# A change to a kernel

A Trainium2 kernel in raw Bass. Each change is traced through the code before it is run; then its result is given, and at the end why.

## The inputs

The reference program's inputs, by name, type and shape:

~~~text
L0_attn_x: float32 [8, 512, 128]
L0_attn_Wg: float32 [128, 128]
L0_attn_bg: float32 [128]
L0_attn_Wi: float32 [128, 128]
L0_attn_bi: float32 [128]
L0_attn_A: float32 [128]
L0_attn_Bp: float32 [128]
L0_attn_Cp: float32 [128]
L0_attn_Dp: float32 [128]
L0_attn_gamma: float32 [128]
L0_attn_beta: float32 [128]
L0_attn_Wfg: float32 [128, 128]
L0_attn_bfg: float32 [128]
L0_attn_Wfu: float32 [128, 128]
L0_attn_bfu: float32 [128]
L0_attn_Wfd: float32 [128, 128]
L0_attn_bfd: float32 [128]
L0_attn_Wo: float32 [128, 128]
L0_attn_bo: float32 [128]
L0_ffn_Wg: float32 [128, 12]
L0_ffn_Wup: float32 [12, 128, 512]
L0_ffn_bup: float32 [12, 512]
L0_ffn_Wdown: float32 [12, 512, 128]
L0_ffn_bdown: float32 [12, 128]
~~~

## The kernel

This version passes the check below. Parts that the changes do not touch are left out, as marked.

~~~python
from contextlib import ExitStack
import concourse.bass as bass
from concourse import mybir
F32 = mybir.dt.float32
BF16 = mybir.dt.bfloat16
F16 = mybir.dt.float16
U32 = mybir.dt.uint32
I32 = mybir.dt.int32
ALU = mybir.AluOpType
ACT = mybir.ActivationFunctionType
AX = mybir.AxisListType
P = 128
D = 128
HID = 512
C = HID // P
E = 12
EX = E + 1
K = 3
T = 4096
NH = 2
NT = T // P // NH
NQ = NT // 4
NTL = (K * NT * P + E * (P - 1)) // P
NG = (NTL + 3) // 4
GA = -((E * (P - 1) - K * NT * P * 3 // 4) // P) // 4
# ... lines 26 to 32 stand in the diff
NYS = 6
NROW = 7
RSQRT_SEED = float(0x5F3759DF)
R2, R1, R0 = 0.375145406, -3.335914569, 5.001549558
COUNTS = "worked out on the chip from counts of at most a half's tokens"
NPH = 4
TILES = [(n, n % 2, k) for n in range(NPH) for k in range(NTL)]
NI = len(TILES)
def size(g):
    return min(4, NTL - 4 * g)
# ... lines 43 to 74 left out
]
TABLES_A = [("V", "A0", 0), ("V", "A1", 1), ("V", "A2", 2)]
# ... lines 77 to 85 stand in the diff
        for x in engines:
            slots[x][i].append((kind, h, q, p))
    def tables(a, b, h, p):
        for engines, kind, at in TABLES_A:
            put(engines, a + at, kind, h, 0, p)
        for engines, kind, at in TABLES_B:
# ... lines 92 to 94 left out
    for engines, kind, q in FIRST:
        put(engines, -1, kind, 0, q, 0)
    for engines, kind, at in BIAS:
        put(engines, at, kind, 0, 0, 0)
    for q in range(NQ):
        for engines, kind, at in ROUTE:
            put(engines, ROUTE_AT[q] + at, kind, 1, q, 0)
    tables(*TABLES_AT[0], 1, 0)
    for n in (1, 2):
        h = n - 1
        for q in range(NQ):
            put("G", NTL * n + max(0, CHAIN[-1][2][NQ - 1] - NTL), "Y", h, q, 0)
        for q in range(NQ):
            for engines, kind, at in CHAIN:
                put(engines, NTL * n + at[q], kind, h, q, 1)
        tables(*(NTL * n + at for at in TABLES_AT[n]), h, 1)
# ... lines 111 to 116 stand in the diff
READ = {("A2", 1): 2, ("A3", 0): 3, ("A5", 1): 2}
def downs(i):
    return [i - 2, i - 1, i] if i == NI - 1 else [i - 2] if i >= 2 else []
def next_group(i):
    n, _, k = TILES[i]
    if k == (2 if n else 3):
# ... lines 123 to 128 stand in the diff
def firsts(i):
    n, _, k = TILES[i]
# ... lines 131 to 135 left out
def ring():
    used, last = {}, {}
    free, now, n = [0] * 4, -1, 0
    def take(step, count):
        nonlocal n
        for u in range(count):
            b = min(range(4), key=lambda x: (free[x], (x - n) % 4))
            used.setdefault(step, []).append((4 + b, last.get(b)))
            last[b] = (step, u)
            free[b] = now + READ.get((step[0], u), 1)
            n = b + 1
    take(("B", 0, 0, 0), 1)
    for i in range(-1, NI):
        now = i
        if i >= 0:
            for n0, j in firsts(i)[0] + firsts(i)[1]:
                take(("X", NG * n0, j, 0), 1)
# ... lines 153 to 159 stand in the diff
    def __init__(self, sem):
        self.sem, self.n = sem, 0
    def on(self, i):
        i.then_inc(self.sem, 1)
        self.n += 1
        return self.n
def macaron_kernel(nc, a, out):
    with ExitStack() as ctx:
        def sb(name, shape, dt=F32):
            return ctx.enter_context(nc.sbuf_tensor(name, shape, dt))
        def sem(name):
            return ctx.enter_context(nc.semaphore(name))
        psum = [ctx.enter_context(nc.psum_tensor(f"ps{i}", [P, 512], F32)) for i in range(8)]
# ... lines 173 to 176 left out
        yk = nc.dram_tensor("yk", [K * NT * P, D], F32, kind="Internal").ap()
        WU = [sb(f"WU{i}", [P, HID]) for i in range(NW)]
        WD = sb("WD", [P, E, HID])
        BU = sb("BU", [P, E * C])
        BD = sb("BD", [P, E * D])
        X = sb("X", [P, NH * NT, D])
        XN = [sb(f"XN{h}", [P, NT, DX[h]]) for h in range(NH)]
# ... lines 184 to 188 left out
        ident = sb("ident", [P, P])
        LT = sb("LT", [P, P], BF16)
        ones = sb("ones", [P, P], BF16)
        ioei, ioe = sb("ioei", [P, EX], I32), sb("ioe", [P, EX])
        capi, cap = sb("capi", [P, EX], I32), sb("cap", [P, EX])
# ... lines 194 to 199 stand in the diff
        st16, mv16 = sb("st16", [P, NT, 6]), sb("mv16", [P, NT, 2])
        v16, nr16, na16, nb16 = (sb(n, [P, NT]) for n in ("v16", "nr16", "na16", "nb16"))
# ... lines 202 to 205 left out
        PI, PM = sb("PI", [P, NT, K], I32), sb("PM", [P, NT, K], I32)
        PF, TF = sb("PF", [P, NT, K]), sb("TF", [P, NT, K])
        SG = sb("SG", [P, NTL], U32)
# ... lines 209 to 215 stand in the diff
        bor = [sb(f"bor{i}", [1, D]) for i in range(3)]
        bob = [sb(f"bob{i}", [1, D], BF16) for i in range(3)]
        BO3 = sb("BO3", [3, D], BF16)
        wfdT, wfo = sb("wfdT", [P, D]), sb("wfo", [P, D])
        sT, tg, ag = ([sb(f"{n}{c}", [P, 512]) for c in range(NQ)] for n in ("sT", "tg", "ag"))
# ... lines 221 to 232 left out
        V = [sb(f"V{h}", [P, NT, 8]) for h in range(NH)]
        dV, eV = sb("dV", [P, NT, K]), sb("eV", [P, NT, K])
        sV, rV = sb("sV", [P, NT]), sb("rV", [P, NT])
        WK = [sb(f"WK{h}", [P, NT, K]) for h in range(NH)]
        SX = [sb(f"SX{h}", [P, K, NT], U32) for h in range(NH)]
        RC = [sb(f"RC{h}", [P, 2, E]) for h in range(NH)]
        cnt, nte, end, base, dlt = (sb(n, [P, EX]) for n in ("cnt", "nte", "end", "base", "dlt"))
# ... lines 240 to 243 left out
        ei, RF, RR = sb("ei", [P, NTL]), sb("RF", [1, NTL]), sb("RR", [1, NTL])
        EF = [sb(f"EF{n}", [P, NTL]) for n in range(NPH)]
# ... lines 246 to 265 stand in the diff
        s_xn, s_tp, s_te, s_lg, s_m, s_ct, s_sx, s_taba, s_tab, s_dV, s_eV, s_sy, s_ep = (sem(n) for n in (
            "s_xn", "s_tp", "s_te", "s_lg", "s_m", "s_ct", "s_sx", "s_taba", "s_tab", "s_dV", "s_eV", "s_sy", "s_ep"))
        s_l0, s_xd, s_xn0, s_m0, s_ct0, s_sl0, s_end, s_tab0, s_tf, s_oh, s_ot, s_to, s_inv, s_sg = (sem(n) for n in (
            "s_l0", "s_xd", "s_xn0", "s_m0", "s_ct0", "s_sl0", "s_end", "s_tab0", "s_tf", "s_oh", "s_ot", "s_to", "s_inv",
            "s_sg"))
        s_x0, s_x1 = ([sem(f"{n}{j}") for j in range(4)] for n in ("s_x0", "s_x1"))
        s_xp0, s_xh0 = sem("s_xp0"), sem("s_xh0")
        s_xg = [sem(f"s_xg{i}") for i in range(NXL)]
        s_sc = [[sem(f"s_sc{h}{x}") for x in "ab"] for h in range(NH)]
        s_pad = [sem(f"s_pad{h}") for h in range(NH)]
        s_w = [sem(f"s_w{i}") for i in range(NW)]
        s_xl = [sem(f"s_xl{i}") for i in range(NXL)]
        s_xp, s_xh, s_row, s_up, s_h, s_dn, s_Y = (sem(n) for n in (
            "s_xp", "s_xh", "s_row", "s_up", "s_h", "s_dn", "s_Y"))
        s_ys, s_yk = ([sem(f"{n}{i}") for i in range(NYS)] for n in ("s_ys", "s_yk"))
        s_yg = [sem(f"s_yg{t}") for t in range(NT)]
        s_cb = [sem(f"s_cb{q}") for q in range(NQ)]
        s_l1, s_l2, s_n1, s_t1, s_e1, s_g2, s_i2, s_a2, s_c1, s_du, s_c2, s_t3, s_l3, s_n3 = (sem(n) for n in (
# ... lines 284 to 291 stand in the diff
        WDf = WD[:, :, :].rearrange("p e n -> p (e n)")
        def drained(use):
            (kind, h, q, p), u = use
            r, c = 4 * (2 * p + h) + q + 1, 4 * h + q + 1
            return {"T": (s_te, r), "L": (s_m, r), "K": (s_sx, r - NQ), "KB": (s_sl0, 1), "I": (s_sg, 1), "A1": (s_e1, c), "A2": ((s_a2, c), (s_c1, 2 * c - 1))[u % 2],
                    "A3": (s_n3, c), "A4": (s_e4, c), "A5": ((s_a5, s_u5)[u % 2], c), "A7": (s_X, c), "W0": (s_wt, 1), "W1": (s_wb, 2),
                    "X": (s_xh, h - h // NG) if h % NG else (s_xh0, 4 * (h // NG) + q + 1), "B": (s_bu, 1)}[kind]
# ... lines 299 to 306 left out
        def stored(m):
            if m < 3 * NG:
                return s_ys[m % NYS], 16 * (m // NYS + 1)
            return s_yk[m % NYS], 16 * sum(size(x % NG) for x in range(3 * NG, m + 1) if x % NYS == m % NYS)
# ... lines 311 to 316 left out
        def _(e):
            w_at, pad_at = {}, {}
            def load_x(q):
                e.dma_start(X[:, 4 * q:4 * q + 4, :], xv[:, 4 * q:4 * q + 4, :]).then_inc(s_x[q], 16)
            load_x(0)
            e.dma_start(wgate[:], a["ffn_Wg"]).then_inc(s_wg, 16)
# ... lines 323 to 329 stand in the diff
            e.dma_start(BD[:], a["ffn_bdown"].rearrange("(o e) d -> o (e d)", o=1).to_broadcast([P, E * D])
                        ).then_inc(s_bd, 16)
            e.wait_ge(s_cst, 1)
            e.dma_start(xn0[0:1, :], pad[0:1, 0:D]).then_inc(s_xn0, 16)
            for q in range(NQ):
                e.wait_ge(*((s_xd, q + 1) if q < NQ - 1 else (s_xn, 1)))
                e.dma_start(xn0[1:1 + NT * P, :].rearrange("(t p) d -> p t d", p=P)[:, 4 * q:4 * q + 4, :],
                            XN[0][:, 4 * q:4 * q + 4, 0:D]).then_inc(s_xn0, 16)
            for q in range(NQ, NH * NQ):
                load_x(q)
            for n in vec:
                e.dma_start(vec[n][:], a["attn_" + n].rearrange("(p o) -> p o", o=1)).then_inc(s_v, 16)
            for n in wat:
                e.dma_start(wat[n][:], a["attn_" + n]).then_inc(s_v, 16)
            e.wait_ge(s_cst, 1)
            for h in range(NH):
                e.dma_start(xs[h][E * CAP:ROWS, :], pad[:, 0:DX[h]]).then_inc(s_pad[h], 16)
# ... lines 347 to 359 left out
            def load_rows(m):
                n, g = m // NG, m % NG
                h = n % 2
                e.wait_ge(*tables_of(n, g))
                at = table(e, eR[n], g, ROWS - P)
                if g == 0:
                    e.wait_ge(*scattered(h, 0, n))
                if g == GA:
                    e.wait_ge(*scattered(h, NQ - 1, n))
                    e.wait_ge(s_pad[h], 16 * (1 + E * ((n + 1) // 2)))
                if m >= NXL:
                    e.wait_ge(s_xp, m - NXL + 1)
                if m >= 3 * NG + NXL:
                    e.wait_ge(s_row, g - NXL + 1)
                for j in range(size(g)):
                    e.dma_start(xl[m % NXL][:, j, 0:DX[h]], xs[h][bass.ds(at[j], P), :]
                                ).then_inc(s_xl[m % NXL] if g else s_x1[j], 16)
            def pads(h, x, p):
                n = 2 * p + h
                if x % 2 == 0:
                    e.wait_ge(s_ep, n)
                    _, at = nc.values_load_multi_w_load_instructions(
# ... lines 382 to 385 left out
                if p and h:
                    e.wait_ge(s_xp, NG * (h + 1))
                for j in (0, 1):
                    e.dma_start(xs[h][bass.ds(pad_at[2 * (x % 2) + j], P), :], pad[:, 0:DX[h]]).then_inc(s_pad[h], 16)
            def bias3():
# ... lines 391 to 396 stand in the diff
                    for t in range(NT):
                        e.wait_ge(s_yg[t], 16 * K)
                e.wait_ge(s_Y, NTL * n + 4 * g + size(g))
                e.dma_start(ys[n % 2].rearrange("(j p) d -> p j d", p=P)[:, 4 * g:4 * g + size(g), :],
                            Ys[m % NYS][:, 0:size(g), :]).then_inc(s_ys[m % NYS], 16)
            def store(g, a=0, b=4):
                e.dma_start(ov[:, 4 * g + a:4 * g + b, :], X[:, 4 * g + a:4 * g + b, :]).then_inc(s_out, 16)
            for i in range(4):
                load_w(i)
            for i, (n, h, k) in enumerate(TILES):
# ... lines 407 to 411 left out
                for q in range(2):
                    if n == 3 and k == FINAL_AT[4 * q + 3] + 4:
# ... lines 414 to 433 stand in the diff
            store(4)
            e.wait_ge(s_fin, 4)
            store(5)
            e.wait_ge(s_fe, 2)
            store(6)
            e.wait_ge(s_fin, 5)
            store(7)
            e.wait_ge(s_fin, 6)
            store(3, 0, 3)
            e.wait_ge(s_fin, 7)
            store(3, 3, 4)
            e.wait_ge(s_out, 16 * (NH * NQ + 1))
        @block.gpsimd
        def _(e):
# ... lines 448 to 450 left out
            e.affine_select(out=ident[:], in_=ident[:], compare_op=ALU.not_equal, fill=1.0, base=0, pattern=[[-1, P]],
                            channel_multiplier=1).then_inc(s_id, 1)
# ... lines 453 to 459 left out
            e.iota(toki[:], [[P, NT]], base=0, channel_multiplier=1).then_inc(s_iota, 1)
            po.on(e.memset(LT[:], 1.0))
            e.wait_ge(s_pool, po.n)
            po.on(e.affine_select(out=LT[:], in_=LT[:], compare_op=ALU.is_gt, fill=0.0, base=0, pattern=[[1, P]],
# ... lines 464 to 469 stand in the diff
                ge0[:], iotl[0:1, 0:4].rearrange("p (i o) -> p i o", o=1).to_broadcast([1, 4, E]),
                end[0:1, 0:E].rearrange("p (o e) -> p o e", o=1).to_broadcast([1, 4, E]), ALU.subtract))
# ... lines 472 to 538 left out
            for i in range(NTL, NI):
                for kind, h, q, p in SLOTS["G"][i]:
# ... lines 541 to 543 left out
                    elif kind == "Y":
                        for t in range(4 * q, 4 * q + 4):
# ... lines 546 to 552 stand in the diff
                scatter_y(3 * NTL + x)
            while got < K * NT:
# ... lines 555 to 557 left out
        def _(e):
            wd_at = {}
            def bank(step, u=0):
                b, before = USED[step][u]
                if before:
                    e.wait_ge(*drained(before))
                return psum[b]
            def turn4(ps, src):
                for j in range(4):
                    i = e.transpose(ps[:, j * P:(j + 1) * P], src[j], ident[:])
# ... lines 568 to 573 stand in the diff
                    e.wait_ge(*((s_xd, r) if r < NQ else (s_xn, r - 3)))
                    turn4(bank(step), xrq).then_inc(s_tp, 1)
                elif kind == "L":
                    e.wait_ge(s_te, r)
                    lg = bank(step)
# ... lines 579 to 581 left out
                elif kind == "KB":
# ... lines 583 to 588 left out
                    e.matmul(ct[:, NT * E:(NT + 1) * E], ones[:], MC16[:, :, NT - 1], start=True, stop=True,
                             skip_group_check=True).then_inc(s_ct0, 1)
# ... lines 591 to 599 left out
                elif kind == "K":
# ... lines 601 to 606 left out
                    e.matmul(ct[:, 4 * E:5 * E], ones[:], MC[q][:, :, 3], start=True, stop=True,
                             skip_group_check=True).then_inc(s_ct, 1)
# ... lines 609 to 621 left out
                elif kind == "A5":
                    e.wait_ge(s_e4, c)
                    e.matmul(bank(step)[:], wat["Wfg"][:], sT[q][:], start=True, stop=True).then_inc(s_g5, 1)
                    e.matmul(bank(step, 1)[:], wat["Wfu"][:], sT[q][:], start=True, stop=True).then_inc(s_i5, 1)
                elif kind == "W0":
                    e.transpose(bank(step)[:, 0:D], wat["Wfd"][:], ident[:]).then_inc(s_wp, 1)
                elif kind == "W1":
# ... lines 629 to 631 left out
                    e.matmul(wo[0:1, D:2 * D], vec["bfd"][:, 0:1], wat["Wo"][:], start=True, stop=True,
                             skip_group_check=True).then_inc(s_wo, 1)
                elif kind == "A7":
                    e.wait_ge(s_u5, c)
                    e.wait_ge(s_wb, 2)
                    e.wait_ge(s_b3, 48)
                    po = bank(step)
                    e.matmul(po[:, :].rearrange("p (t d) -> p t d", d=D), ones[0:3, :],
                             BO3[:, :].rearrange("p (o d) -> p o d", o=1).to_broadcast([3, 4, D]), start=True, stop=True)
                    for j in range(4):
# ... lines 642 to 647 stand in the diff
                e.wait_ge(*landed(m))
                for j in range(size(g)):
                    i = e.transpose(ps[:, j * P:(j + 1) * P], xl[m % NXL][:, j, 0:D], ident[:])
# ... lines 651 to 654 left out
            def turn_first(n, j):
# ... lines 656 to 658 left out
                e.transpose(ps[:, 0:P], xl[m % NXL][:, j, 0:D], ident[:]).then_inc(s_xp0 if j < 3 else s_xp, 1)
# ... lines 660 to 666 left out
            def up(i):
                n, h, k = TILES[i]
                m, j = NG * n + k // 4, k % 4
                e.wait_ge(s_w[i % NW], 16 * (i // NW + 1))
                e.wait_ge(*((s_xh, m - n) if k >= 4 else (s_xh0, 4 * n + j + 1)))
                if i >= 2:
# ... lines 673 to 679 stand in the diff
                r = wd_at.pop((NG * n + k // 4, k % 4))
                e.wait_ge(s_h, i + 1)
                if i >= 2:
                    e.wait_ge(s_Y, i - 1)
                for c in range(C):
                    x = e.matmul(YB[i % 2][:, 0:D], hT[i % 3][:, c * P:(c + 1) * P], WDf[:, bass.ds(r + c * P, P)],
# ... lines 686 to 692 stand in the diff
            warm(26)
            for step in SLOTS["P"][-1]:
# ... lines 695 to 698 left out
            e.wait_ge(s_wdn, 16 * E)
            e.wait_ge(s_v, 16 * (len(vec) + len(wat)))
            for i in range(NI):
# ... lines 702 to 708 left out
                if next_group(i) is not None and next_group(i) % NG:
                    turn_x(next_group(i))
                for step in SLOTS["P"][i]:
# ... lines 712 to 730 stand in the diff
                if kind == "T":
                    e.wait_ge(s_tp, r)
                    e.activation(sT[q][:], ps[0][:], ACT.Copy).then_inc(s_te, 1)
# ... lines 734 to 754 left out
                elif kind == "A1":
                    e.wait_ge(s_t1, c)
                    e.activation(sT[q][:], ps[0][:], ACT.Copy).then_inc(s_e1, 1)
                elif kind in ("A2", "A5"):
# ... lines 759 to 764 stand in the diff
                elif kind == "C2":
                    e.wait_ge(s_c1, 2 * c)
                    e.activation(ag[q][:], tg[q][:], ACT.Copy, scale=cD[:, 0:1]).then_inc(s_du, 1)
# ... lines 768 to 777 left out
                elif kind == "W0":
                    e.wait_ge(s_wp, 1)
                    e.activation(wfdT[:], ps[0][:, 0:D], ACT.Copy).then_inc(s_wt, 1)
                elif kind == "W1":
                    e.wait_ge(s_wo, 1)
                    e.wait_ge(s_wb, 1)
                    e.activation(wfo[:], ps[0][:, 0:D], ACT.Copy, scale=0.5).then_inc(s_wb, 1)
# ... lines 785 to 789 left out
                elif kind == "Z":
                    n = 2 * p + h
                    e.wait_ge(s_dV, n + 1)
                    e.activation(eV[:], dV[:], ACT.Exp).then_inc(s_eV, 1)
                    e.activation(gl[:], gl[:], ACT.Gelu)
            def turn_x(m):
                n, g = m // NG, m % NG
                w = size(g) * P
                e.wait_ge(*tables_of(n, g))
# ... lines 799 to 808 stand in the diff
                    e.wait_ge(*tables_of(n, 0))
# ... lines 810 to 819 stand in the diff
                b = b_at.pop((NG * n + k // 4, k % 4))
                e.wait_ge(s_up, i + 1)
                if i >= 3:
                    e.wait_ge(s_dn, i - 2)
# ... lines 824 to 828 left out
            e.activation(BU[:], psum[USED[("B", 0, 0, 0)][0][0]][:, 0:E * C], ACT.Copy).then_inc(s_bu, 1)
# ... lines 830 to 832 left out
            for i in range(NI):
# ... lines 834 to 841 left out
                if k == 2 and n:
                    m = NG * n - 1
                    e.wait_ge(s_Y, NTL * n)
                    e.dma_start(ys[(n - 1) % 2].rearrange("(j p) d -> p j d", p=P)[:, 4 * (NG - 1):NTL, :],
                                Ys[m % NYS][:, 0:size(NG - 1), :]).then_inc(s_ys[m % NYS], 16)
                if next_group(i) is not None and next_group(i) % NG:
                    turn_x(next_group(i))
# ... lines 849 to 864 stand in the diff
            dv = Tick(s_dv)
            bd_at = {}
            def stat(q, j, src):
                dv.on(e.bn_stats(st6[q][:, j, :], src))
# ... lines 869 to 904 left out
            def combine2(h, t):
# ... lines 906 to 919 left out
                stat(q, t % 4, X[:, NT * h + t, :])
                e.wait_ge(*((s_cb[q], h + 1) if t % 4 else (s_dv, dv.n - 1)))
# ... lines 922 to 927 stand in the diff
                ps = [psum[b] for b, _ in USED.get(step, [])]
                if kind == "N":
                    if p == 0:
                        e.wait_ge(s_x[g], 16)
# ... lines 932 to 937 left out
                elif kind == "L":
                    lg = ps[0]
# ... lines 940 to 960 left out
                    if h:
# ... lines 962 to 967 stand in the diff
                    e.wait_ge(s_ct, r - NQ)
# ... lines 969 to 997 left out
                    dv.on(e.tensor_tensor_scan(sT[q][:], vec["A"][:, 0:1].to_broadcast([P, 512]), tg[q][:], 0.0,
                                               ALU.mult, ALU.add))
                elif kind == "C3":
                    e.wait_ge(s_du, c)
                    e.wait_ge(s_dv, dv.n)
                    e.scalar_tensor_tensor(sT[q][:], sT[q][:], cB[:, 0:1], ag[q][:], ALU.mult, ALU.add).then_inc(s_c2, 1)
# ... lines 1004 to 1010 left out
                elif kind == "U5":
# ... lines 1012 to 1016 left out
                    e.scalar_tensor_tensor(tg[q][:], tg[q][:], 1.0, ag[q][:], ALU.add, ALU.mult).then_inc(s_u5, 1)
                elif kind == "A7":
                    e.wait_ge(s_p7, c)
# ... lines 1020 to 1026 stand in the diff
                    for n in range(3):
                        e.tensor_copy(bob[n][:], bor[n][:]).then_inc(s_bp, 1)
                        e.wait_ge(s_bp, 2 * n + 1)
                        if n < 2:
# ... lines 1031 to 1036 stand in the diff
                    e.tensor_scalar(cD[:], vec["Dp"][:], 0.5, None, ALU.mult)
                    dv.on(e.tensor_tensor(bc[:], vec["Bp"][:], vec["Cp"][:], ALU.mult))
                    e.wait_ge(s_dv, dv.n)
                    e.tensor_scalar(cB[:], bc[:], 0.5, None, ALU.mult).then_inc(s_ac, 1)
                elif kind in ("F0", "F1", "F2", "F3"):
                    combine(2, 4 * q + int(kind[1]))
                    if kind == "F3":
                        e.tensor_copy(gl[:], one[:, 0:1]).then_inc(s_fin, 1)
# ... lines 1045 to 1153 left out
            def first():
# ... lines 1155 to 1182 left out
                for q in range(NQ):
                    lg = psum[USED[("L", 0, q, 0)][0][0]]
# ... lines 1185 to 1274 left out
            def turn_x(m):
# ... lines 1276 to 1278 left out
                if n == 3:
                    if g:
                        e.wait_ge(*landed(m))
# ... lines 1282 to 1299 stand in the diff
                m = NG * n + k // 4
                if k % 4 == 0 and m >= NYS:
                    e.wait_ge(*stored(m - NYS))
                e.tensor_tensor(Ys[m % NYS][:, k % 4, :], YB[i % 2][:, 0:D], BD[:, bass.ds(bd_at.pop((m, k % 4)), D)],
# ... lines 1304 to 1309 stand in the diff
            dv.on(e.memset(run4[:], 1.0))
# ... lines 1311 to 1315 left out
            e.memset(pad[:, DX[1] - 1:DX[1]], OUTSIDE).then_inc(s_cst, 1)
            e.wait_ge(s_iota, 1)
            e.tensor_copy(XN[1][:, :, DX[1] - 1], ytki[:])
            e.tensor_copy(ioe[:], ioei[:])
# ... lines 1320 to 1325 stand in the diff
            dv.on(e.tensor_copy(iotl[:], iotli[:]))
            first()
            e.wait_ge(s_bd, 16)
            turn_x(0)
            for i in range(NI):
# ... lines 1331 to 1334 left out
                for step in SLOTS["V"][i]:
# ... lines 1336 to 1352 stand in the diff
                    if t == 14:
                        e.wait_ge(s_dv, dv.n)
                    e.tensor_copy(gl[:], one[:, 0:1]).then_inc(s_fin, 1)
# ... lines 1356 to 1376 left out
~~~

## The check

Each version is built for the chip and then run in the instruction-level simulator with its race detector on. The run must end, and the outputs must be finite and agree with the reference within bounds. A version can fail by a data race, a semaphore race, a deadlock, NaN or inf, wrong values, a read of memory that it has not written, or a refusal by the build. The simulator fills memory that was never written with NaN and refuses most reads of bytes that still belong to an earlier tile.

## Change 1, to the kernel above

~~~diff
--- before.py
+++ after.py
@@ -26,7 +26,7 @@
 NA = 4 * GA
 CAP = NT * P + P
 ROWS = E * CAP + P
-DX = (D, D + 4)
+DX = (D, D + 7)
 OUTSIDE = 1.0e5
 NW = 6
 NXL = 3
@@ -77,9 +77,15 @@
 TABLES_B = [("V", "Z0", 0), ("A", "Z", 1), ("V", "Z1", 1), ("V", "Z2", 2), ("V", "Z3", 3), ("V", "Y0", 4), ("V", "Y1", 5),
             ("V", "Y2", 6), ("V", "Y3", 7)]
 TABLES_AT = ((34, 38), (48, 62), (50, 64))
-FETCHED = tuple(min(K * NT, 6 + (13 * k) // 25) for k in range(NTL))
-FINAL_AT = tuple(next((k + 8 for k in range(NTL - 8) if FETCHED[k] >= K * (t + 1)), NTL) for t in range(NT))
+GO = NG - 3
+NO = NTL - 4 * GO
+FETCHED = tuple(min(K * NT, 6 + (3 * k) // 5) for k in range(4 * GO))
+FINAL_AT = tuple(next((k + 12 + k // 15 for k in range(42) if FETCHED[k] >= K * (t + 1)), NTL) for t in range(NT))
 LATE = tuple(t for t in range(NT) if FINAL_AT[t] == NTL)
+HOTS = [("A", "OA", 45, 0), ("V", "OV", 46, 0), ("A", "OA", 49, 1), ("V", "OV", 50, 1), ("A", "OA", 51, 2),
+        ("V", "OV", 52, 2)]
+HOTS += [("V", "H", min(4 * GO + x + 2, NTL - 1), x) for x in range(NO)]
+HOTS += [("P", "H", min(4 * GO + x + 3, NTL - 1), x) for x in range(NO)]
 def schedule():
     slots = {x: {i: [] for i in range(-1, NI)} for x in "PAVGS"}
     def put(engines, i, kind, h, q, p):
@@ -111,6 +117,8 @@
     for t in range(NT):
         if t not in LATE:
             put("V", NTL * 3 + FINAL_AT[t], f"F{t % 4}", 0, t // 4, 1)
+    for engines, kind, at, x in HOTS:
+        put(engines, NTL * 3 + at, kind, 1, x, 2)
     return slots
 SLOTS = schedule()
 RING = {"T": 1, "L": 1, "K": 1, "KB": 1, "I": 1, "A1": 1, "A2": 2, "A3": 1, "A4": 1, "A5": 2, "A7": 1, "W0": 1, "W1": 1}
@@ -123,6 +131,8 @@
         return NG * n + 1
     if k == 1 and n:
         return NG * n
+    if n == 3 and k >= 4 * GO:
+        return {4 * GO: NG * n + NG - 2, 4 * GO + 2: NG * n + NG - 1}.get(k)
     if k and k % 4 == 0 and k // 4 + 1 < NG:
         return NG * n + k // 4 + 1
     return None
@@ -153,7 +163,8 @@
             if next_group(i) is not None and next_group(i) % NG:
                 take(("X", next_group(i), 0, 0), 1)
         for step in SLOTS["P"][i]:
-            take(step, RING[step[0]])
+            if step[0] != "H":
+                take(step, RING[step[0]])
     return used, last
 USED, LAST = ring()
 class Tick:
@@ -194,6 +205,9 @@
         ioci, ioc = sb("ioci", [P, NT], I32), sb("ioc", [P, NT])
         iotli, iotl = sb("iotli", [P, NTL], I32), sb("iotl", [P, NTL])
         toki, ytki = sb("toki", [P, NT], I32), sb("ytki", [P, NT], I32)
+        io5, qoff, tb = sb("io5", [P, 512]), sb("qoff", [P, NQ]), sb("tb", [P, NO, NQ])
+        dl, em, eqo = sb("dl", [P, NO, K]), sb("em", [P, NO, 2]), sb("eqo", [P, NO, 2])
+        wr, sl, rl = (sb(n, [P, NO]) for n in ("wr", "sl", "rl"))
         iopi, iop = sb("iopi", [P, P], I32), sb("iop", [P, P], F16)
         iotpi, iotp = sb("iotpi", [P, NTL], I32), sb("iotp", [P, NTL], F16)
         tok = sb("tok", [P, NT])
@@ -209,7 +223,7 @@
         ge0, EFf, ei0 = sb("ge0", [1, 4, E]), sb("EFf", [1, 4]), sb("ei0", [1, 4])
         eF = sb("eF", [1, 4], U32)
         EFp, eip = sb("EFp", [1, NTL]), sb("eip", [1, NTL])
-        gl = sb("gl", [P, 1])
+        gl, go = sb("gl", [P, 1]), sb("go", [P, 1])
         one = sb("one", [P, EX])
         pad = sb("pad", [P, DX[1]])
         bur = sb("bur", [E * C, P])
@@ -246,20 +260,23 @@
         eB, eD, eW, eR = ([sb(f"{x}{n}", [1, NTL], U32) for n in range(NPH)] for x in ("eB", "eD", "eW", "eR"))
         eP = [sb(f"eP{n}", [1, E], U32) for n in range(NPH)]
         xl = [sb(f"xl{i}", [P, 4, DX[1]]) for i in range(NXL)]
-        xT = [sb(f"xT{i}", [P, 512]) for i in range(2)]
+        xT = [sb(f"xT{i}", [P, 512]) for i in range(3)]
         hT = [sb(f"hT{i}", [P, HID]) for i in range(3)]
         Ys = [sb(f"Ys{i}", [P, 4, D]) for i in range(NYS)]
         eq, dk = sb("eq", [P, 4, 2]), sb("dk", [P, 4])
         row = [sb(f"row{i}", [P, 4], U32) for i in range(NROW)]
         YG = sb("YG", [P, NT, K, D])
-        YL = WD[:, :, :].rearrange("p e n -> p (e n)").rearrange("p (t k d) -> p t k d", k=K, d=D)
+        YLW = WD[:, :, :].rearrange("p e n -> p (e n)").rearrange("p (t k d) -> p t k d", k=K, d=D)
+        YL = [XN[h][:, :, :].rearrange("p t d -> p (t d)")[:, 0:4 * K * D].rearrange("p (t k d) -> p t k d", k=K, d=D)
+              for h in range(NH)] + [YLW[:, 0:4], YLW[:, 4:8]]
+        HOT = [sT, tg, ag]
         hot = YG[:, :, :, :].rearrange("p t k d -> p (t k d)").bitcast(F16)
         PO = hot[:, 0:NT * K * P].rearrange("p (t k r) -> p t k r", k=K, r=P)
         TO = hot[:, NT * K * P:NT * K * (P + NTL)].rearrange("p (t k i) -> p t k i", k=K, i=NTL)
         TE = hot[:, NT * K * (P + NTL):NT * K * (P + 2 * NTL)].rearrange("p (t k i) -> p t k i", k=K, i=NTL)
         s_x = [sem(f"s_x{i}") for i in range(NH * NQ)]
-        s_wg, s_v, s_bur, s_bor, s_b3, s_wdn, s_bd = (sem(n) for n in (
-            "s_wg", "s_v", "s_bur", "s_bor", "s_b3", "s_wdn", "s_bd"))
+        s_wg, s_v, s_bur, s_b3, s_wdn, s_bd = (sem(n) for n in (
+            "s_wg", "s_v", "s_bur", "s_b3", "s_wdn", "s_bd"))
         s_dv, s_pool = sem("s_dv"), sem("s_pool")
         s_iota, s_id, s_lt, s_cst, s_bp, s_ac, s_but, s_bu = (sem(n) for n in (
             "s_iota", "s_id", "s_lt", "s_cst", "s_bp", "s_ac", "s_but", "s_bu"))
@@ -284,8 +301,8 @@
             "s_l1", "s_l2", "s_n1", "s_t1", "s_e1", "s_g2", "s_i2", "s_a2", "s_c1", "s_du", "s_c2", "s_t3", "s_l3", "s_n3"))
         s_t4, s_e4, s_g5, s_i5, s_a5, s_u5, s_wp, s_wt, s_wo, s_wb, s_p7, s_X = (sem(n) for n in (
             "s_t4", "s_e4", "s_g5", "s_i5", "s_a5", "s_u5", "s_wp", "s_wt", "s_wo", "s_wb", "s_p7", "s_X"))
-        s_fin, s_out, s_fs, s_fp, s_fe = (sem(n) for n in ("s_fin", "s_out", "s_fs", "s_fp", "s_fe"))
-        s_fy = [sem(f"s_fy{q}") for q in range(NQ)]
+        s_fin, s_out, s_fs, s_fp, s_fe, s_zk, s_ol, s_oe, s_ho, s_hd = (sem(n) for n in (
+            "s_fin", "s_out", "s_fs", "s_fp", "s_fe", "s_zk", "s_ol", "s_oe", "s_ho", "s_hd"))
         xv = a["x"].rearrange("b s d -> (b s) d").rearrange("(t p) d -> p t d", p=P)
         ov = out.rearrange("b s d -> (b s) d").rearrange("(t p) d -> p t d", p=P)
         wup = a["ffn_Wup"].rearrange("e p n -> (e p) n")
@@ -323,7 +340,7 @@
             for q in range(1, NQ):
                 load_x(q)
             e.dma_start(bur[:], a["ffn_bup"].rearrange("e (c d) -> (e c) d", d=P)).then_inc(s_bur, 16)
-            e.dma_start(bor[0][:], a["attn_bo"].rearrange("(o d) -> o d", o=1)).then_inc(s_bor, 16)
+            e.dma_start(bor[0][:], a["attn_bo"].rearrange("(o d) -> o d", o=1)).then_inc(s_bur, 16)
             for x in range(E):
                 e.dma_start(WD[:, x, :].rearrange("p (c d) -> p c d", d=D),
                             a["ffn_Wdown"][x].rearrange("(c p) d -> p c d", p=P)).then_inc(s_wdn, 16)
@@ -391,6 +408,11 @@
                 for n in range(3):
                     e.wait_ge(s_bp, 2 * n + 1)
                     e.dma_start(BO3[n:n + 1, :], bob[n][:]).then_inc(s_b3, 16)
+            def zero_yk(x):
+                if x == 0:
+                    e.wait_ge(s_iota, 2)
+                e.dma_start(yk.rearrange("(p t k) d -> p t k d", t=NT, k=K)[:, 4 * (x // K):4 * (x // K) + 4, x % K, :],
+                            ag[NQ - 1][:].rearrange("p (t d) -> p t d", d=D)).then_inc(s_zk, 16)
             def store_y(m):
                 n, g = m // NG, m % NG
                 if n == 2 and g == 0:
@@ -414,20 +436,25 @@
                         e.wait_ge(s_fin, q + 1)
                         store(q)
                 m = NG * n + k // 4
-                if n and k % 4 == 0 and k // 4 + 2 < NG:
+                if n == 0 and k % 2 == 0 and 12 <= k < 12 + 2 * NQ * K:
+                    zero_yk((k - 12) // 2)
+                if n and k % 4 == 0 and k // 4 + 2 < NG - (n == 3):
                     load_rows(m + 2)
+                if n == 3 and k == 4 * (GO - 1) + 1:
+                    load_rows(NG * 4 - 1)
                 if i + 4 < NI:
                     load_w(i + 4)
                 if n < 3 and k % 4 == 2 and k >= 4:
                     store_y(m - 1)
                 if n + 1 < NPH and k in (NTL - 3, NTL - 2):
                     load_rows(NG * (n + 1) + k - (NTL - 3))
-            e.wait_ge(s_dn, NI)
-            for m in range(4 * NG - NYS, 4 * NG):
+            for m in range(3 * NG + GO - NYS, 3 * NG + GO):
                 e.wait_ge(*stored(m))
             for q in range(NQ):
+                if q == 2:
+                    e.wait_ge(s_dn, NI)
                 src = yk.rearrange("(p t k) d -> p t k d", t=NT, k=K)
-                e.dma_start(YL[:, 4 * q:4 * q + 4, :, :], src[:, 4 * q:4 * q + 4, :, :]).then_inc(s_fy[q], 16)
+                e.dma_start(YL[q], src[:, 4 * q:4 * q + 4, :, :]).then_inc(s_x[q], 16)
             e.wait_ge(s_fin, 3)
             store(2)
             e.wait_ge(s_fe, 1)
@@ -464,6 +491,9 @@
                                   channel_multiplier=-1))
             e.wait_ge(s_pool, po.n)
             e.memset(ones[:], 1.0).then_inc(s_lt, 1)
+            e.iota(ag[2][:].bitcast(I32).rearrange("p (j r) -> p j r", r=P), [[K, 4], [K * NT, P]], base=0,
+                   channel_multiplier=0)
+            e.memset(ag[NQ - 1][:], 0.0).then_inc(s_iota, 1)
             e.wait_ge(s_iota, 1)
             e.wait_ge(s_end, 1)
             po.on(e.tensor_tensor(
@@ -546,7 +576,8 @@
                             for k in range(K):
                                 gather_y(h, t, k)
             got = 0
-            for x in range(NTL):
+            e.wait_ge(s_zk, 16 * NQ * K)
+            for x in range(4 * GO):
                 while got < FETCHED[x]:
                     gather_y(2, got // K, got % K)
                     got += 1
@@ -568,6 +599,9 @@
                 return i
             def side(step):
                 kind, h, q, p = step
+                if kind == "H":
+                    spread(q)
+                    return
                 r, c = 4 * (2 * p + h) + q + 1, 4 * h + q + 1
                 xrq = [XN[h][:, 4 * q + j, 0:D] for j in range(4)]
                 if kind == "T":
@@ -642,6 +676,19 @@
                         i = e.matmul(po[:, j * P:(j + 1) * P], tg[q][:, j * P:(j + 1) * P], wfo[:],
                                      start=False, stop=True, skip_group_check=True)
                     i.then_inc(s_p7, 1)
+            def spread(x):
+                i = NI - NO + x
+                m, j = 3 * NG + TILES[i][2] // 4, TILES[i][2] % 4
+                if x == 0:
+                    for b in range(NQ):
+                        e.wait_ge(*drained(LAST[b]))
+                e.wait_ge(s_ho, x + 1)
+                e.wait_ge(s_Y, i + 1)
+                for q in range(NQ):
+                    for t in range(4):
+                        z = e.matmul(psum[4 + q][:, t * P:(t + 1) * P], HOT[x % 3][q][:, t * P:(t + 1) * P],
+                                     Ys[m % NYS][:, j, :], start=(x == 0), stop=True, skip_group_check=True)
+                z.then_inc(s_hd, 1)
             def turn_x(m):
                 n, g = m // NG, m % NG
                 ps = bank(("X", m, 0, 0))
@@ -673,7 +720,7 @@
                     e.wait_ge(s_h, i - 1)
                 for c in range(C):
                     x = e.matmul(HB[i % 2][:, c * P:(c + 1) * P], WU[i % NW][:, c * P:(c + 1) * P],
-                                 xT[m % 2][:, j * P:(j + 1) * P], start=True, stop=True)
+                                 xT[m % 3][:, j * P:(j + 1) * P], start=True, stop=True)
                 x.then_inc(s_up, 1)
             def down(i):
                 n, h, k = TILES[i]
@@ -686,7 +733,7 @@
                                  start=(c == 0), stop=(c == C - 1))
                 x.then_inc(s_dn, 1)
             e.wait_ge(s_id, 1)
-            e.wait_ge(s_bur, 16)
+            e.wait_ge(s_bur, 32)
             e.transpose(bank(("B", 0, 0, 0))[:, 0:E * C], bur[:], ident[0:E * C, 0:E * C]).then_inc(s_but, 1)
             e.wait_ge(s_lt, 1)
             e.wait_ge(s_wg, 16)
@@ -712,19 +759,24 @@
                     side(step)
             for x, q in enumerate((0, 2)):
                 g = NQ + q
-                e.wait_ge(*drained(LAST[x]))
-                e.matmul(psum[4 + x][:], ident[:], X[:, 4 * g:4 * g + 4, :].rearrange("p t d -> p (t d)"),
-                         start=True, stop=False)
+                e.matmul(psum[4 + q][:], ident[:], X[:, 4 * g:4 * g + 4, :].rearrange("p t d -> p (t d)"),
+                         start=False, stop=True, skip_group_check=True)
                 for k in range(K):
                     e.wait_ge(s_fs, K * x + k + 1)
-                    i = e.matmul(psum[4 + x][:].rearrange("p (t d) -> p t d", d=D), ident[:], YL[:, 4 * q:4 * q + 4, k, :],
-                                 start=False, stop=(k == K - 1))
+                    i = e.matmul(psum[4 + q][:].rearrange("p (t d) -> p t d", d=D), ident[:], YL[q][:, :, k, :],
+                                 start=False, stop=True, skip_group_check=True)
                 i.then_inc(s_fp, 1)
         @block.scalar
         def _(e):
             b_at = {}
             def side(step):
                 kind, h, q, p = step
+                if kind == "OA":
+                    w = size(GO + q)
+                    e.wait_ge(s_ol, q + 1)
+                    e.activation(dl[:, 0:w, :], dl[:, 0:w, :], ACT.Exp).then_inc(s_oe, 1)
+                    e.activation(go[:], go[:], ACT.Gelu)
+                    return
                 r, c = 4 * (2 * p + h) + q + 1, 4 * h + q + 1
                 xrq = [XN[h][:, 4 * q + j, 0:D] for j in range(4)]
                 ps = [psum[b] for b, _ in USED.get(step, [])]
@@ -759,6 +811,8 @@
                     e.wait_ge(*((s_g2, c) if kind == "A2" else (s_g5, c)))
                     half, whole = (bgh, vec["bg"]) if kind == "A2" else (bfgh, vec["bfg"])
                     e.wait_ge(s_ac, 1)
+                    if kind == "A2" and h == 0 and q == NQ - 1:
+                        e.wait_ge(s_zk, 16 * NQ * K)
                     e.activation(tg[q][:], ps[0][:], ACT.Tanh, bias=half[:, 0:1], scale=0.5)
                     e.activation(ag[q][:], ps[0][:], ACT.Identity, bias=whole[:, 0:1]).then_inc(
                         s_a2 if kind == "A2" else s_a5, 1)
@@ -799,10 +853,10 @@
                 for j, v in enumerate(table(e, eB[n], g, C * (E - 1))):
                     b_at[(m, j)] = v
                 e.wait_ge(s_xp, m + 1)
-                if m >= 2:
-                    n2, g2 = (m - 2) // NG, (m - 2) % NG
+                if m >= 3:
+                    n2, g2 = (m - 3) // NG, (m - 3) % NG
                     e.wait_ge(s_up, NTL * n2 + 4 * g2 + size(g2))
-                e.activation(xT[m % 2][:, 0:w], psum[USED[("X", m, 0, 0)][0][0]][:, 0:w], ACT.Copy).then_inc(s_xh, 1)
+                e.activation(xT[m % 3][:, 0:w], psum[USED[("X", m, 0, 0)][0][0]][:, 0:w], ACT.Copy).then_inc(s_xh, 1)
             def turn_first(n, j):
                 m = NG * n
                 if j == 0:
@@ -810,10 +864,10 @@
                     for x, v in enumerate(table(e, eB[n], 0, C * (E - 1))):
                         b_at[(m, x)] = v
                     if n:
-                        n2, g2 = (m - 2) // NG, (m - 2) % NG
+                        n2, g2 = (m - 3) // NG, (m - 3) % NG
                         e.wait_ge(s_up, NTL * n2 + 4 * g2 + size(g2))
                 e.wait_ge(*((s_xp0, 3 * n + j + 1) if j < 3 else (s_xp, m + 1)))
-                e.activation(xT[m % 2][:, j * P:(j + 1) * P], psum[USED[("X", m, j, 0)][0][0]][:, 0:P], ACT.Copy
+                e.activation(xT[m % 3][:, j * P:(j + 1) * P], psum[USED[("X", m, j, 0)][0][0]][:, 0:P], ACT.Copy
                              ).then_inc(s_xh0, 1)
             def gelu(i):
                 n, h, k = TILES[i]
@@ -849,16 +903,16 @@
                 for step in SLOTS["A"][i]:
                     side(step)
             for x, q in enumerate((0, 2)):
-                e.wait_ge(s_fy[q], 16)
+                e.wait_ge(s_x[q], 32)
                 for k in range(K):
                     for j in range(4):
-                        y = YL[:, 4 * q + j, k, :]
+                        y = YL[q][:, j, k, :]
                         i = e.activation(y, y, ACT.Copy, scale=WK[1][:, 4 * q + j, k:k + 1])
                     i.then_inc(s_fs, 1)
             for x, q in enumerate((0, 2)):
                 g = NQ + q
                 e.wait_ge(s_fp, x + 1)
-                e.activation(X[:, 4 * g:4 * g + 4, :].rearrange("p t d -> p (t d)"), psum[4 + x][:], ACT.Copy
+                e.activation(X[:, 4 * g:4 * g + 4, :].rearrange("p t d -> p (t d)"), psum[4 + q][:], ACT.Copy
                              ).then_inc(s_fe, 1)
         @block.vector
         def _(e):
@@ -922,6 +976,9 @@
                 stat(q, t % 4 + 1, X[:, NT * h + t + 1, :])
             def side(step):
                 kind, h, q, p = step
+                if kind in ("OV", "H"):
+                    weigh(q) if kind == "OV" else hots(q)
+                    return
                 r, c = 4 * (2 * p + h) + q + 1, 4 * h + q + 1
                 g = 4 * h + q
                 xq = [X[:, 4 * g + j, :] for j in range(4)]
@@ -962,6 +1019,7 @@
                         if p:
                             e.wait_ge(*scattered(h, q, 1))
                         e.tensor_copy(XN[1][:, 4 * q:4 * q + 4, D:D + K], IX[q][:, :, 0:K])
+                        e.tensor_copy(XN[1][:, 4 * q:4 * q + 4, D + K:D + 2 * K], v[:, :, 0:K])
                 elif kind == "K":
                     ct = ps[0]
                     before = cap[:, 0:E] if q == 0 else RC[h][:, (q - 1) % 2, :]
@@ -1020,7 +1078,7 @@
                     x4 = X[:, 4 * g:4 * g + 4, :]
                     e.tensor_tensor(x4, x4, ps[0][:, :].rearrange("p (t d) -> p t d", d=D), ALU.add).then_inc(s_X, 1)
                 elif kind == "W1":
-                    e.wait_ge(s_bor, 16)
+                    e.wait_ge(s_bur, 32)
                     e.wait_ge(s_wo, 1)
                     e.tensor_tensor(bor[0][:], bor[0][:], ps[0][0:1, D:2 * D], ALU.add).then_inc(s_wb, 1)
                     e.wait_ge(s_wb, 1)
@@ -1031,6 +1089,8 @@
                             e.tensor_tensor(bor[n + 1][:], bor[n][:], bob[n][:], ALU.subtract).then_inc(s_bp, 1)
                             e.wait_ge(s_bp, 2 * n + 2)
                 elif kind == "B3":
+                    e.wait_ge(s_iota, 2)
+                    e.tensor_copy(io5[:], ag[2][:].bitcast(I32))
                     e.wait_ge(s_v, 16 * (len(vec) + len(wat)))
                     e.tensor_scalar(bgh[:], vec["bg"][:], 0.5, None, ALU.mult)
                     e.tensor_scalar(bfgh[:], vec["bfg"][:], 0.5, None, ALU.mult)
@@ -1282,18 +1342,48 @@
                     else:
                         for j in range(4):
                             e.wait_ge(s_x1[j], 16 * n)
+                    hit = eq[:, 0:k, :] if g < GO else eqo[:, 4 * (g - GO):4 * (g - GO) + k, :]
                     dv.on(e.tensor_tensor(
-                        eq[:, 0:k, :], xl[m % NXL][:, 0:k, D + 1:D + K],
+                        hit, xl[m % NXL][:, 0:k, D + 1:D + K],
                         EF[n][:, 4 * g:4 * g + k].rearrange("p (j o) -> p j o", o=1).to_broadcast([P, k, 2]), ALU.is_equal))
                     e.wait_ge(s_dv, dv.n)
-                    dv.on(e.scalar_tensor_tensor(dk[:, 0:k], eq[:, 0:k, 1], 2.0, eq[:, 0:k, 0], ALU.mult, ALU.add))
-                    e.wait_ge(s_dv, dv.n)
-                    if g >= NROW:
-                        e.wait_ge(*stored(m - NROW))
-                    e.tensor_tensor(row[g % NROW][:, 0:k], dk[:, 0:k], xl[m % NXL][:, 0:k, DX[1] - 1], ALU.add
-                                    ).then_inc(s_row, 1)
+                    if g < GO:
+                        dv.on(e.scalar_tensor_tensor(dk[:, 0:k], eq[:, 0:k, 1], 2.0, eq[:, 0:k, 0], ALU.mult, ALU.add))
+                        e.wait_ge(s_dv, dv.n)
+                        if g >= NROW:
+                            e.wait_ge(*stored(m - NROW))
+                        e.tensor_tensor(row[g % NROW][:, 0:k], dk[:, 0:k], xl[m % NXL][:, 0:k, DX[1] - 1], ALU.add
+                                        ).then_inc(s_row, 1)
+                    else:
+                        at = 4 * (g - GO)
+                        lg = xl[m % NXL][:, 0:k, D + K:D + 2 * K]
+                        dv.on(e.tensor_tensor(
+                            tb[:, at:at + k, :], xl[m % NXL][:, 0:k, DX[1] - 1:DX[1]].to_broadcast([P, k, NQ]),
+                            qoff[:, :].rearrange("p (o q) -> p o q", o=1).to_broadcast([P, k, NQ]), ALU.subtract))
+                        e.tensor_tensor(dl[:, at:at + k, :], lg, lg[:, :, 0:1].to_broadcast([P, k, K]), ALU.subtract
+                                        ).then_inc(s_ol, 1)
                 for j, v in enumerate(table(e, eD[n], g, D * (E - 1))):
                     bd_at[(m, j)] = v
+            def weigh(x):
+                a, b = 4 * x, 4 * x + size(GO + x)
+                e.wait_ge(s_oe, x + 1)
+                dv.on(e.tensor_scalar(em[:, a:b, :], dl[:, a:b, 1:K], 1.0, None, ALU.subtract))
+                dv.on(e.tensor_reduce(sl[:, a:b], dl[:, a:b, :], AX.X, ALU.add))
+                e.wait_ge(s_dv, dv.n - 1)
+                dv.on(e.tensor_tensor(em[:, a:b, :], em[:, a:b, :], eqo[:, a:b, :], ALU.mult))
+                e.wait_ge(s_dv, dv.n - 1)
+                dv.on(e.reciprocal(rl[:, a:b], sl[:, a:b]))
+                e.wait_ge(s_dv, dv.n - 1)
+                dv.on(e.scalar_tensor_tensor(wr[:, a:b], em[:, a:b, 0], 1.0, em[:, a:b, 1], ALU.add, ALU.add))
+                e.wait_ge(s_dv, dv.n)
+                dv.on(e.scalar_tensor_tensor(wr[:, a:b], wr[:, a:b], 0.5, rl[:, a:b], ALU.mult, ALU.mult))
+            def hots(x):
+                if x >= 3:
+                    e.wait_ge(s_hd, x - 2)
+                e.wait_ge(s_dv, dv.n)
+                for q in range(NQ):
+                    i = e.tensor_scalar(HOT[x % 3][q][:], io5[:], tb[:, x, q:q + 1], wr[:, x:x + 1], ALU.is_equal, ALU.mult)
+                i.then_inc(s_ho, 1)
             def bias_down(i):
                 n, h, k = TILES[i]
                 e.wait_ge(s_dn, i + 1)
@@ -1304,6 +1394,7 @@
                                 ALU.add).then_inc(s_Y, 1)
             e.memset(one[:], 1.0)
             e.memset(gl[:], 0.0)
+            e.memset(go[:], 0.0)
             e.memset(nte[:], 0.0)
             e.memset(nfa[:], 0.0)
             dv.on(e.memset(run[:], 1.0))
@@ -1320,6 +1411,7 @@
             e.tensor_copy(cap[:], capi[:])
             e.tensor_scalar(capt[:], capi[:, 0:E], 1.0 / P, None, ALU.mult)
             e.tensor_copy(ioc[:], ioci[:])
+            e.tensor_scalar(qoff[:], ioci[:, 0:NQ], 4.0 * K / P, None, ALU.mult)
             e.tensor_copy(iop[:], iopi[:])
             e.tensor_copy(iotp[:], iotpi[:])
             e.tensor_scalar(tok[:], toki[:], 1.0, None, ALU.add)
@@ -1336,17 +1428,17 @@
                     side(step)
             def last(q):
                 g = NQ + q
-                e.wait_ge(s_fy[q], 16)
+                e.wait_ge(s_x[q], 32)
                 for k in range(K):
                     for j in range(4):
                         if k:
                             e.wait_ge(s_dv, dv.n - 3)
-                        i = e.scalar_tensor_tensor(X[:, 4 * g + j, :], YL[:, 4 * q + j, k, :],
-                                                   WK[1][:, 4 * q + j, k:k + 1], X[:, 4 * g + j, :], ALU.mult, ALU.add)
-                        if k == K - 1 and j == 3:
-                            i.then_inc(s_fin, 1)
-                        else:
-                            dv.on(i)
+                        dv.on(e.scalar_tensor_tensor(X[:, 4 * g + j, :], YL[q][:, j, k, :], WK[1][:, 4 * q + j, k:k + 1],
+                                                     X[:, 4 * g + j, :], ALU.mult, ALU.add))
+                e.wait_ge(s_hd, NO)
+                e.wait_ge(s_dv, dv.n)
+                x4 = X[:, 4 * g:4 * g + 4, :].rearrange("p t d -> p (t d)")
+                e.tensor_tensor(x4, x4, psum[4 + q][:], ALU.add).then_inc(s_fin, 1)
             for t in LATE:
                 combine(2, t)
                 if t in (11, 14, 15):
~~~

### Trace

1. Hunks in order.
 - DX[1] becomes 135, so XN[1], xl, pad and xs[1] widen.
 - GO = 12, NO = 11, new FETCHED, FINAL_AT and HOTS; HOTS are put in phase 3 slots and skipped by ring().
 - next_group sends groups 13 and 14 to k = 48 and 50.
 - New SBUF: io5, qoff, tb, dl, em, eqo, wr, sl, rl, go, a third xT. YL moves to XN[0], XN[1] and half of WD. HOT = sT, tg, ag.
 - s_bor and s_fy go; s_bur counts to 32, s_x[0..3] to 32. New: s_zk, s_ol, s_oe, s_ho, s_hd.
 - SP: zero_yk, moved load_rows, shorter stored waits, fetches into YL.
 - Pool: iota in ag[2], zeros in ag[3], s_iota to 2, scatter over 48 tiles.
 - PE: spread() accumulates into banks 4 to 7; the final matmuls join those banks.
 - ACT: OA, an s_zk wait, xT mod 3. DVE: v columns, eqo/tb/dl, weigh, hots, a new last().

2. Constants. NTL = 7668 // 128 = 59, NG = 15, NI = 236. FETCHED[41] = 6 + 24 = 30, so t = 9 is the last scheduled final and LATE = 10..15. Entry 47 is 34; the remaining 14 gathers fall to `while got < K * NT`. The counts agree with `if t in (11, 14, 15)`.

3. Is ag[2] or ag[3] overwritten too early? The io5 copy precedes the cB instruction that increments s_ac on the same FIFO queue, and A2 has `e.wait_ge(s_ac, 1)`. zero_yk issues 12 DMAs at k = 12, 14, ..., 34 of phase 0, and A2 for q = 3, h = 0 waits for 16 * 12 on s_zk. The chain for h = 0 is placed from phase 1 on, so no cycle forms. The yk scatters also follow `e.wait_ge(s_zk, 16 * NQ * K)`.

4. Semaphore merges. bur and bor both add 16 to s_bur and both printed waits ask for 32, which only both completions give. The s_x[q] fetch comes at the end of SP's stream, long after the 16 level has been consumed.

5. YL. Each view needs 4 * 3 * 128 = 1536 floats; XN[0] has 2048 per partition. Scatters out of XN are complete before the phase 2 and 3 rows are loaded from group GA on (`scattered(h, NQ - 1, n)`). The WD halves follow `e.wait_ge(s_dn, NI)`, placed at q == 2.

6. Row loads. m = 59 is loaded at k = 45 and waits for s_xp 57, given by group 11's transpose at k = 40, and for s_row 14 - 3 + 1 = 12. Only g < 12 increments s_row, so 12 is exactly reached. stored(51..56) covers all six slots; Ys for groups 12 to 14 is not refilled. xT mod 3 with `m - 3` keeps its reuse wait consistent in turn_x, turn_first and up.

7. Does the new tail deadlock? Vector H x runs at k = min(50 + x, 58), PE H x at min(51 + x, 58). hots(8) wants s_hd 6, from spread(5) at PE k = 56. hots(10) wants 8, from spread(7) at k = 58, which wants Y of tile k = 55 and s_ho 8 from vector k = 57. The printed PE loop leaves the down calls in lines ahead of the slots; downs at NI - 1 includes the last tile. No cycle appears in what is printed. OA at 45, 49, 51 follow turns at 44, 48, 50 and precede OV at 46, 50, 52.

8. One-hot arithmetic. io5 holds 3j + 48r. A row's token base is taken as 48p + 12q' + 3j'; ioci's iota is left out, but a step of 128 gives qoff = 12q. A false match needs 12(q' - q) + 3(j' - j) to be a multiple of 48; its size is at most 45 and only zero fits, which forces q' = q and j' = j. weigh waits for em, sl and rl in turn before each use, and selects exp(v_k - v_0) through eqo. Padding rows carry OUTSIDE and match nothing.

9. Banks 4 to 7. Before x = 0, spread waits on `drained(LAST[b])` for all four; the last possible is X of m = 59, s_xh 59 - 3 = 56, which ACT's 56 group copies reach. The last ring take is at k = 50, ahead of spread(0) at k = 51. Nothing else writes these banks later except the final matmuls.

10. Accumulation flags in spread: inside `for q`, `for t in range(4)` writes `psum[4 + q][:, t * P:(t + 1) * P]` with `start=(x == 0)`. Four groups therefore share one 2 KiB bank and the same quadrants. Does each start stay within its 128 columns? The Trainium skill's page on PSUM says the first matmul of a group clears the has_written bits over the whole bank of the written quadrants, data untouched.
 - x = 0, t = 0: bits clear, columns 0-127 written and set.
 - t = 1: the bank's bits clear again, columns 128-255 set; columns 0-127 keep data with clear bits.
 - t = 2, then t = 3: only 384-511 end up set.
 - x = 1, start False: at t = 0, 1, 2 the bits are clear, so the product overwrites; at t = 3 it adds.
 - x = 2 to 10: all bits set, all add.
 So tile 48's contribution is lost for t = 0, 1, 2 in every q.

11. Is that loss made good elsewhere? `skip_group_check=True` silences a check, not the bits. The final `ident` matmuls and last() only add to what the banks hold. A7 in the same file starts its bank with one 512-column matmul and uses start=False for the four slices, which avoids this clearing.

12. Is tile 48 populated? 6144 assignments fill at least 48 tiles, and padding of 12 experts normally adds several, so index 48 usually holds real rows. About three quarters of its rows, those with t % 4 < 3, lose a term 0.5 * softmax weight * expert output. The result stays finite.

13. Forecast: waits, slots and buffers close as far as the printed lines show. Step 10 is deterministic on every schedule and leaves missing expert terms in half 1's output: finite, wrong values. The remaining doubt is the size of the missing terms against unseen bounds and how full tile 48 is.

Verdict before the run: it gives wrong values (chance of passing: 13 in 100).

### Result

The version produced NaN or inf.

~~~text
NonfiniteError: rl has 271 nonfinite elements, 52.9296875%
~~~

## Trying a fix

The message counts 271 of 512 elements of rl, so a four-tile group. `turn_x` stores logit differences in `dl[:, at:at + k, :]`, with at = 4 * (g - GO), and `weigh` reads `dl[:, a:b, :]` from a = 4 * x. The added OA line exponentiates `dl[:, 0:w, :]` for every q. Group 12 comes out right; for group 13, columns 4 to 7 keep raw differences. A row with three equal logits, likely padding, sums to 0 instead of 3, and `reciprocal` gives inf. OA must use columns 4 * q onward; q = 2 has the same slip. Step 10's separate fault in `spread` is mended too: one 512-column product of `ones` with the zero column 0 of `LT` opens each bank, as A7 opens its bank, and every slice adds.

~~~diff
--- before.py
+++ after.py
@@ -683,4 +683,7 @@
                     for b in range(NQ):
                         e.wait_ge(*drained(LAST[b]))
+                    for b in range(NQ):
+                        e.matmul(psum[4 + b][:], ones[:], LT[:, 0:1].to_broadcast([P, 512]), start=True, stop=True,
+                                 skip_group_check=True)
                 e.wait_ge(s_ho, x + 1)
                 e.wait_ge(s_Y, i + 1)
@@ -688,5 +691,5 @@
                     for t in range(4):
                         z = e.matmul(psum[4 + q][:, t * P:(t + 1) * P], HOT[x % 3][q][:, t * P:(t + 1) * P],
-                                     Ys[m % NYS][:, j, :], start=(x == 0), stop=True, skip_group_check=True)
+                                     Ys[m % NYS][:, j, :], start=False, stop=True, skip_group_check=True)
                 z.then_inc(s_hd, 1)
             def turn_x(m):
@@ -775,5 +778,5 @@
                     w = size(GO + q)
                     e.wait_ge(s_ol, q + 1)
-                    e.activation(dl[:, 0:w, :], dl[:, 0:w, :], ACT.Exp).then_inc(s_oe, 1)
+                    e.activation(dl[:, 4 * q:4 * q + w, :], dl[:, 4 * q:4 * q + w, :], ACT.Exp).then_inc(s_oe, 1)
                     e.activation(go[:], go[:], ACT.Gelu)
                     return
~~~

Each OA now covers exactly the columns that its `weigh` reads, so every sum lies between 1 and 3 and rl is finite. The zero products set all 512 columns' bits before the slices add, after all four banks are drained. No semaphore count or SBUF space changes. The new operand is a broadcast bf16 column, a form close to A7's. The main risk is a later fault hidden by this early stop, in the fetch into YL or the final sums. Chance of passing: 69 in 100.

The patched version failed with a data race.

~~~text
RaceCondition: Single-core race (core 0)
READ(go) without proper synchronization with prior op WRITE(go) which is Activation instruction #1201, but this READ is only synchronized with Activation instructions through #1199.
Prior Instruction I-23007 : ACT Activation out=[dt.float32@go_set:[[1, 128], [1, 1]]] in=[dt.float32@go_set:[[1, 128], [1, 1]], 0, 1, 0] func=ActivationFunctionType.Gelu 
Current Instruction I-23077 : ACT Activation out=[dt.float32@go_set:[[1, 128], [1, 1]]] in=[dt.float32@go_set:[[1, 128], [1, 1]], 0, 1, 0] func=ActivationFunctionType.Gelu 
~~~

### A second try, on top of the first

The inf in rl is gone; a fault that it hid now shows. The added `e.activation(go[:], go[:], ACT.Gelu)` runs in place in each OA, at k = 45, 49 and 51. The second reads and rewrites what the first, ACT #1201, wrote. Between them OA waits only for s_ol q + 1, and s_oe is carried by the Exp in front, so nothing signals the Gelu's end. The message has ACT ordered only through #1199, and a queue's order does not make a read after a write safe. The q = 2 call has the same slip. The `gl` call in Z, which the kernel already passed with, is left alone. The value is never used, so a repair needs no handshake: one `go` column per q ends the sharing, without another semaphore.

~~~diff
--- before.py
+++ after.py
@@ -224,5 +224,5 @@
         eF = sb("eF", [1, 4], U32)
         EFp, eip = sb("EFp", [1, NTL]), sb("eip", [1, NTL])
-        gl, go = sb("gl", [P, 1]), sb("go", [P, 1])
+        gl, go = sb("gl", [P, 1]), sb("go", [P, NG - GO])
         one = sb("one", [P, EX])
         pad = sb("pad", [P, DX[1]])
@@ -779,5 +779,5 @@
                     e.wait_ge(s_ol, q + 1)
                     e.activation(dl[:, 4 * q:4 * q + w, :], dl[:, 4 * q:4 * q + w, :], ACT.Exp).then_inc(s_oe, 1)
-                    e.activation(go[:], go[:], ACT.Gelu)
+                    e.activation(go[:, q:q + 1], go[:, q:q + 1], ACT.Gelu)
                     return
                 r, c = 4 * (2 * p + h) + q + 1, 4 * h + q + 1
~~~

NG - GO is 3, and HOTS gives OA q = 0, 1 and 2 once each, so every column is read and written by one Gelu only. The Vector memset of `go[:]` fills all three and precedes the tick that s_ol brings. SBUF grows by two floats per partition. What remains is a fault further on that the race stopped the run from reaching: the one-hot writes, the zero products, or the fetch into YL. Chance of passing: 68 in 100.

The patched version passed the check.

The run confirms the OA slice and the separate `go` columns: neither message returns. The patch cures both and keeps the early weighting. It adds no wait, only four more products on PE's queue. The second try took the racing pair for q = 0 and q = 1, but the message gives only instruction numbers, and by the printed waits the pair is more likely q = 1 and q = 2. `up(i)` waits for s_h i - 1 before it gives the s_up that `gelu(i)` waits for. So at k = 49 ACT is already ordered behind the gelu of tile 47, past the first `go` call, while at k = 51 it is ordered only behind that of tile 49, just in front of the second. This takes `gelu(i)` to run ahead of the slots of the same i; its call is in left-out lines. The try's "nothing signals the Gelu's end" is therefore too broad: a later ACT instruction's increment can cover it, and for q = 2 none did in time. The zero products and `start=False` were never run alone, so their need is not proven by the check, and the patched version was not run on a chip. That padding has equal logits rests on left-out lines.

## Why change 1 failed

Two rules from the code decide it. A stage must transform the slice that its producer filled and its consumer reads. A read of an earlier instruction's output needs a wait or an explicit drain that covers its end, on one engine (here ACT) too. Before the change there was neither `dl` nor `go`.

A chip would be harmed too (not run): by the code alone, real rows of groups 13 and 14 would get weights from unexponentiated differences. The `go` calls put no output at risk, since no other printed line uses the value; there the second try answers the check alone.

The trace in hindsight. Step 7 checked only the slots of `OA` and `OV`, and step 8 said that `weigh` "selects exp(v_k - v_0) through eqo". Both took the exponential as done; running `OA` for q = 1 would have shown columns 0 to 3 against 4 to 7. Step 8 also held that padding rows "match nothing", which is harmless only while the weight is finite: zero times inf is not zero. No step asked what orders the in-place Gelu calls on `go`.

Step 12's "The result stays finite" and step 13's forecast of finite, wrong values fell with this: the run met inf in `rl`.

Step 10 stands as a fault on a chip: by the Trainium skill's PSUM page each `start=(x == 0)` clears the bits of the whole bank, so tile 48's terms would be overwritten in the first three of four slices (not run). Neither message came from it, and the patched version mends it together with the rest, so these runs do not show whether the check would have failed on it.

To carry over. When a new stage works on one buffer group by group, write out the slice of producer, transform and consumer for the second group as well as the first, and try an all-equal padding row in any reciprocal that follows. Ask the same of a scratch value that each call reads and rewrites: what signals the end of the call before?
